# Filler matmuls on the tensor engine in the last batch's tail

A Trainium2 kernel in raw Bass, reviewed for correctness before it was run.

## The reference

~~~python
import numpy as np
import jax
import jax.numpy as jnp
def _softmax(x, axis=-1):
    return jax.nn.softmax(x, axis=axis)
def _gelu(x):
    return jax.nn.gelu(x, approximate=True)
def _silu(x):
    return jax.nn.silu(x)
def _sigmoid(x):
    return jax.nn.sigmoid(x)
def _layernorm(x, axis=-1, eps=1e-05):
    m = jnp.mean(x, axis=axis, keepdims=True)
    v = jnp.var(x, axis=axis, keepdims=True)
    return (x - m) / jnp.sqrt(v + eps)
def _scatter_add(tgt, idx, src, axis=0):
    return tgt.at[idx].add(src)
def _segment_sum(src, seg, n):
    return jax.ops.segment_sum(src, seg, n)
kernel_name = 'mk_decoder_postln_d1_seqx_r4_60ae14'
def setup_inputs(seed: int=0):
    np.random.seed(seed)
    _w = jnp.asarray
    def _rec_inputs():
        import jax
        import jax.numpy as jnp
        _rk = jax.random.key(seed)
        x = -0.0005207 + 1.001 * jax.random.normal(jax.random.fold_in(_rk, 1), (8, 512, 256), jnp.float32)
        _lenS = 512 - jax.random.randint(jax.random.fold_in(_rk, 7), (8,), 0, max(1, 512 // 4) + 1, jnp.int32)
        _lenS2 = 1601 - jax.random.randint(jax.random.fold_in(_rk, 8), (8,), 0, max(1, 1601 // 4) + 1, jnp.int32)
        _ctx_1024P = jax.random.normal(jax.random.fold_in(_rk, 11), (8, 16, 256), jnp.float32)
        _ctx_1024c = jax.random.dirichlet(jax.random.fold_in(_rk, 511), 0.3 * jnp.ones((16,), jnp.float32), (8, 1601))
        _ctx_1024t = jnp.einsum('bsk,bkd->bsd', _ctx_1024c, _ctx_1024P)
        _ctx_1024t = _ctx_1024t * jax.lax.rsqrt(jnp.mean(jnp.square(_ctx_1024t)) + 1e-12) * 0.953939
        ctx_1024 = 2.81802e-05 + 1.00001 * (_ctx_1024t + 0.3 * jax.random.normal(jax.random.fold_in(_rk, 611), (8, 1601, 256), jnp.float32))
        _validS = jnp.arange(512)[None, :] < _lenS[:, None]
        _validS2 = jnp.arange(1601)[None, :] < _lenS2[:, None]
        _causal = jnp.tril(jnp.ones((512, 512), dtype=bool))
        mask_Bx1x1xS2_bf1 = jnp.ones((8, 1, 1, 1601), dtype=bool)
        return (x, ctx_1024, mask_Bx1x1xS2_bf1)
    x, ctx_1024, mask_Bx1x1xS2_bf1 = _rec_inputs()
    def _L0_attn_setup():
        import jax, jax.numpy as jnp
        import numpy as np
        DIMS, HEAD = (256, 16)
        HD = DIMS // HEAD
        MAX_ITER = 3
        B, T = (4, 512)
        def _ln(x, w, eps=1e-05):
            m = jnp.mean(x, axis=-1, keepdims=True)
            v = jnp.var(x, axis=-1, keepdims=True)
            return (x - m) * jax.lax.rsqrt(v + eps) * w
        key = jax.random.key(seed)
        ks = jax.random.split(key, 10)
        n = lambda k, s: jax.random.normal(k, s, jnp.float32) * 0.02
        z = lambda s: jnp.zeros(s, jnp.float32)
        o = lambda s: jnp.ones(s, jnp.float32)
        return {'x': jax.random.normal(ks[0], (B, T, DIMS), jnp.float32), 'Wq': n(ks[1], (DIMS, DIMS)), 'bq': z((DIMS,)), 'Wk': n(ks[2], (DIMS, DIMS)), 'Wv': n(ks[3], (DIMS, DIMS)), 'bv': z((DIMS,)), 'Wo': n(ks[4], (DIMS, DIMS)), 'bo': z((DIMS,)), 'lna_w': o((DIMS,)), 'lnc_w': o((HD,)), 'lnd_w': o((HD,)), 'Wlq': n(ks[5], (HD, HD)), 'blq': z((HD,)), 'Wlk': n(ks[6], (HD, HD)), 'blk': z((HD,)), 'Wlv': n(ks[7], (HD, HD)), 'blv': z((HD,)), 'temp': jnp.float32(1.0), 'threshold': jnp.float32(0.01), 'factor': jnp.float32(0.1)}
    _L0_attn_all = _L0_attn_setup()
    _L0_attn_in = {k: v for k, v in _L0_attn_all.items() if k in ('Wq', 'bq', 'Wk', 'Wv', 'bv', 'Wo', 'bo', 'lna_w', 'lnc_w', 'lnd_w', 'Wlq', 'blq', 'Wlk', 'blk', 'Wlv', 'blv', 'temp', 'threshold', 'factor')}
    del _L0_attn_all
    def _L0_xattn_setup():
        import jax, jax.numpy as jnp
        import numpy as np
        D_MODEL = 256
        N_HEADS = 16
        D_HEAD = D_MODEL // N_HEADS
        def _split_heads(x):
            B, L, D = x.shape
            return x.reshape(B, L, N_HEADS, D_HEAD).transpose(0, 2, 1, 3)
        key = jax.random.key(seed)
        ks = jax.random.split(key, 6)
        B, LQ, LK = (4, 128, 1024)
        scale = 1.0 / np.sqrt(D_MODEL)
        return {'q_in': jax.random.normal(ks[0], (B, LQ, D_MODEL), dtype=jnp.float32), 'mem': jax.random.normal(ks[1], (B, LK, D_MODEL), dtype=jnp.float32), 'mem_mask': jnp.ones((B, 1, 1, LK), dtype=bool), 'Wq': jax.random.normal(ks[2], (D_MODEL, D_MODEL), dtype=jnp.float32) * scale, 'Wk': jax.random.normal(ks[3], (D_MODEL, D_MODEL), dtype=jnp.float32) * scale, 'Wv': jax.random.normal(ks[4], (D_MODEL, D_MODEL), dtype=jnp.float32) * scale, 'Wo': jax.random.normal(ks[5], (D_MODEL, D_MODEL), dtype=jnp.float32) * scale}
    _L0_xattn_all = _L0_xattn_setup()
    _L0_xattn_in = {k: v for k, v in _L0_xattn_all.items() if k in ('Wq', 'Wk', 'Wv', 'Wo')}
    del _L0_xattn_all
    def _L0_ffn_setup():
        import jax, jax.numpy as jnp
        import numpy as np
        B, T, D, H, R, N = (16, 256, 256, 64, 64, 8)
        key = jax.random.key(seed)
        ks = jax.random.split(key, 8)
        s = lambda k, shape, fan: jax.random.normal(k, shape, jnp.float32) / np.sqrt(fan)
        return {'x': jax.random.normal(ks[0], (B, T, D), jnp.float32), 'W_base': s(ks[1], (D, D), D), 'b_base': jnp.zeros((D,), jnp.float32), 'W_enc': s(ks[2], (N, D, H), D), 'b_enc': jnp.zeros((N, H), jnp.float32), 'W_dec': s(ks[3], (N, H, D), H), 'b_dec': jnp.zeros((N, D), jnp.float32), 'W_down': s(ks[4], (N, D, R), D), 'b_down': jnp.zeros((N, R), jnp.float32), 'W_up': s(ks[5], (N, R, D), R), 'b_up': jnp.zeros((N, D), jnp.float32), 'connected_idx': jnp.arange(N, dtype=jnp.int32)}
    _L0_ffn_all = _L0_ffn_setup()
    _L0_ffn_in = {k: v for k, v in _L0_ffn_all.items() if k in ('W_base', 'b_base', 'W_enc', 'b_enc', 'W_dec', 'b_dec', 'W_down', 'b_down', 'W_up', 'b_up', 'connected_idx')}
    del _L0_ffn_all
    return {'x': x, 'ctx_1024': ctx_1024, 'mask_Bx1x1xS2_bf1': mask_Bx1x1xS2_bf1, 'L0_attn_Wq': _L0_attn_in['Wq'], 'L0_attn_bq': _L0_attn_in['bq'], 'L0_attn_Wk': _L0_attn_in['Wk'], 'L0_attn_Wv': _L0_attn_in['Wv'], 'L0_attn_bv': _L0_attn_in['bv'], 'L0_attn_Wo': _L0_attn_in['Wo'], 'L0_attn_bo': _L0_attn_in['bo'], 'L0_attn_lna_w': _L0_attn_in['lna_w'], 'L0_attn_lnc_w': _L0_attn_in['lnc_w'], 'L0_attn_lnd_w': _L0_attn_in['lnd_w'], 'L0_attn_Wlq': _L0_attn_in['Wlq'], 'L0_attn_blq': _L0_attn_in['blq'], 'L0_attn_Wlk': _L0_attn_in['Wlk'], 'L0_attn_blk': _L0_attn_in['blk'], 'L0_attn_Wlv': _L0_attn_in['Wlv'], 'L0_attn_blv': _L0_attn_in['blv'], 'L0_attn_temp': _L0_attn_in['temp'], 'L0_attn_threshold': _L0_attn_in['threshold'], 'L0_attn_factor': _L0_attn_in['factor'], 'L0_xattn_Wq': _L0_xattn_in['Wq'], 'L0_xattn_Wk': _L0_xattn_in['Wk'], 'L0_xattn_Wv': _L0_xattn_in['Wv'], 'L0_xattn_Wo': _L0_xattn_in['Wo'], 'L0_ffn_W_base': _L0_ffn_in['W_base'], 'L0_ffn_b_base': _L0_ffn_in['b_base'], 'L0_ffn_W_enc': _L0_ffn_in['W_enc'], 'L0_ffn_b_enc': _L0_ffn_in['b_enc'], 'L0_ffn_W_dec': _L0_ffn_in['W_dec'], 'L0_ffn_b_dec': _L0_ffn_in['b_dec'], 'L0_ffn_W_down': _L0_ffn_in['W_down'], 'L0_ffn_b_down': _L0_ffn_in['b_down'], 'L0_ffn_W_up': _L0_ffn_in['W_up'], 'L0_ffn_b_up': _L0_ffn_in['b_up'], 'L0_ffn_connected_idx': _L0_ffn_in['connected_idx']}
def reference(x, ctx_1024, mask_Bx1x1xS2_bf1, L0_attn_Wq, L0_attn_bq, L0_attn_Wk, L0_attn_Wv, L0_attn_bv, L0_attn_Wo, L0_attn_bo, L0_attn_lna_w, L0_attn_lnc_w, L0_attn_lnd_w, L0_attn_Wlq, L0_attn_blq, L0_attn_Wlk, L0_attn_blk, L0_attn_Wlv, L0_attn_blv, L0_attn_temp, L0_attn_threshold, L0_attn_factor, L0_xattn_Wq, L0_xattn_Wk, L0_xattn_Wv, L0_xattn_Wo, L0_ffn_W_base, L0_ffn_b_base, L0_ffn_W_enc, L0_ffn_b_enc, L0_ffn_W_dec, L0_ffn_b_dec, L0_ffn_W_down, L0_ffn_b_down, L0_ffn_W_up, L0_ffn_b_up, L0_ffn_connected_idx):
    import jax
    import jax.numpy as jnp
    def _L0_attn_ref(x, Wq, bq, Wk, Wv, bv, Wo, bo, lna_w, lnc_w, lnd_w, Wlq, blq, Wlk, blk, Wlv, blv, temp, threshold, factor):
        import jax, jax.numpy as jnp
        import numpy as np
        DIMS, HEAD = (256, 16)
        HD = DIMS // HEAD
        MAX_ITER = 3
        B, T = (4, 512)
        def _ln(x, w, eps=1e-05):
            m = jnp.mean(x, axis=-1, keepdims=True)
            v = jnp.var(x, axis=-1, keepdims=True)
            return (x - m) * jax.lax.rsqrt(v + eps) * w
        Bn, Tn, D = x.shape
        H, hd = (HEAD, HD)
        temp0 = jax.lax.stop_gradient(temp)
        thr = jax.lax.stop_gradient(threshold)
        fac = jax.lax.stop_gradient(factor)
        scale = hd ** (-0.25)
        xn = _ln(x, lna_w)
        q = (xn @ Wq.T + bq) * scale
        k = xn @ Wk.T * scale
        v = xn @ Wv.T + bv
        shp = lambda t: t.reshape(Bn, Tn, H, hd).transpose(0, 2, 1, 3)
        q, k, v = (shp(q), shp(k), shp(v))
        E = H
        sm_scale = 1.0 / float(np.sqrt(hd))
        qcur, kcur, vcur = (q, k, v)
        prev = jnp.zeros_like(q)
        attn_out = jnp.zeros_like(q)
        done = jnp.asarray(False)
        for it in range(MAX_ITER):
            ql = qcur[:, :, :E] @ Wlq.T + blq
            kl = kcur[:, :, :E] @ Wlk.T + blk
            vl = vcur[:, :, :E] @ Wlv.T + blv
            t_it = temp0 + 0.005 * it
            tscale = jnp.where((t_it != 1.0) & (t_it > 0), jax.lax.rsqrt(t_it), 1.0)
            qs = _ln(ql, lnc_w) * tscale
            ks_ = _ln(kl, lnd_w)
            logits = jnp.einsum('bhqd,bhkd->bhqk', qs, ks_) * sm_scale
            ai = jnp.einsum('bhqk,bhkd->bhqd', jax.nn.softmax(logits, axis=-1), vl)
            iter_out = jnp.zeros_like(qcur).at[:, :, :E].set(ai)
            diff = jnp.mean(jnp.abs(iter_out - prev))
            attn_out = jnp.where(done, attn_out, iter_out)
            done = done | (diff < thr + fac * diff) & (it > 0)
            prev = iter_out
            qcur = qcur + iter_out
            kcur, vcur = (kl, vl)
        out = attn_out.transpose(0, 2, 1, 3).reshape(Bn, Tn, D)
        return out @ Wo.T + bo
    def _L0_xattn_ref(q_in, mem, mem_mask, Wq, Wk, Wv, Wo):
        import jax, jax.numpy as jnp
        import numpy as np
        D_MODEL = 256
        N_HEADS = 16
        D_HEAD = D_MODEL // N_HEADS
        def _split_heads(x):
            B, L, D = x.shape
            return x.reshape(B, L, N_HEADS, D_HEAD).transpose(0, 2, 1, 3)
        q = _split_heads(q_in @ Wq.T)
        k = _split_heads(mem @ Wk.T)
        v = _split_heads(mem @ Wv.T)
        scores = jnp.einsum('bhqd,bhkd->bhqk', q, k) / jnp.sqrt(jnp.float32(D_HEAD))
        scores = jnp.where(mem_mask, scores, -jnp.inf)
        attn = jax.nn.softmax(scores, axis=-1)
        out = jnp.einsum('bhqk,bhkd->bhqd', attn, v)
        B, H, LQ, Dh = out.shape
        out = out.transpose(0, 2, 1, 3).reshape(B, LQ, H * Dh)
        return out @ Wo.T
    def _L0_ffn_ref(x, W_base, b_base, W_enc, b_enc, W_dec, b_dec, W_down, b_down, W_up, b_up, connected_idx):
        import jax, jax.numpy as jnp
        import numpy as np
        B, T, D, H, R, N = (16, 256, 256, 64, 64, 8)
        base = jnp.einsum('btd,de->bte', x, W_base) + b_base
        h = jax.nn.relu(jnp.einsum('btd,ndh->nbth', x, W_enc) + b_enc[:, None, None, :])
        recon = jnp.einsum('nbth,nhd->nbtd', h, W_dec) + b_dec[:, None, None, :]
        losses = jnp.mean((recon - x[None]) ** 2, axis=(2, 3))
        top1 = jnp.argmin(losses, axis=0)
        adp = connected_idx[top1]
        Wd, bd = (W_down[adp], b_down[adp])
        Wu, bu = (W_up[adp], b_up[adp])
        mid = jax.nn.relu(jnp.einsum('btd,bdr->btr', x, Wd) + bd[:, None, :])
        adapter_out = jnp.einsum('btr,brd->btd', mid, Wu) + bu[:, None, :]
        return base + adapter_out
    x = _layernorm(x + _L0_attn_ref(x, L0_attn_Wq, L0_attn_bq, L0_attn_Wk, L0_attn_Wv, L0_attn_bv, L0_attn_Wo, L0_attn_bo, L0_attn_lna_w, L0_attn_lnc_w, L0_attn_lnd_w, L0_attn_Wlq, L0_attn_blq, L0_attn_Wlk, L0_attn_blk, L0_attn_Wlv, L0_attn_blv, L0_attn_temp, L0_attn_threshold, L0_attn_factor), axis=-1)
    x = _layernorm(x + _L0_xattn_ref(x, ctx_1024, mask_Bx1x1xS2_bf1, L0_xattn_Wq, L0_xattn_Wk, L0_xattn_Wv, L0_xattn_Wo), axis=-1)
    x = _layernorm(x + _L0_ffn_ref(x, L0_ffn_W_base, L0_ffn_b_base, L0_ffn_W_enc, L0_ffn_b_enc, L0_ffn_W_dec, L0_ffn_b_dec, L0_ffn_W_down, L0_ffn_b_down, L0_ffn_W_up, L0_ffn_b_up, L0_ffn_connected_idx), axis=-1)
    return x
_drawn_inputs = setup_inputs
def setup_inputs(seed=0):
    import zlib
    import numpy as np
    out = dict(_drawn_inputs(seed))
    spreads = {'L0_attn_bq': (0.0, 0.8),
     'L0_attn_bv': (0.0, 0.8),
     'L0_attn_bo': (0.0, 0.1),
     'L0_attn_lna_w': (1.0, 0.6),
     'L0_attn_lnc_w': (1.0, 0.6),
     'L0_attn_lnd_w': (1.0, 0.6),
     'L0_attn_blq': (0.0, 0.8),
     'L0_attn_blk': (0.0, 0.8),
     'L0_attn_blv': (0.0, 0.8),
     'L0_ffn_b_base': (0.0, 0.1),
     'L0_ffn_b_enc': (0.0, 0.1),
     'L0_ffn_b_dec': (0.0, 0.1),
     'L0_ffn_b_down': (0.0, 0.1),
     'L0_ffn_b_up': (0.0, 0.1)}
    factors = {'L0_attn_Wq': 8.0,
     'L0_attn_Wk': 8.0,
     'L0_attn_Wv': 8.0,
     'L0_attn_Wo': 8.0,
     'L0_attn_Wlq': 8.0,
     'L0_attn_Wlk': 8.0,
     'L0_attn_Wlv': 8.0}
    for name, (base, spread) in spreads.items():
        noise = np.random.default_rng([zlib.crc32(name.encode()), seed]).standard_normal(out[name].shape)
        drawn = base * np.exp(spread * noise) if base else spread * noise
        out[name] = jnp.asarray(drawn.astype(out[name].dtype))
    for name, factor in factors.items():
        out[name] = (out[name] * factor).astype(out[name].dtype)
    return out
~~~

## The kernel before

This version passed the check below.

Parts that the change does not touch are left out, as marked.

~~~python
from contextlib import ExitStack
import concourse.bass as bass
from concourse import mybir
F32 = mybir.dt.float32
BF16 = mybir.dt.bfloat16
U8 = mybir.dt.uint8
I32 = mybir.dt.int32
ALU = mybir.AluOpType
ACT = mybir.ActivationFunctionType
AX = mybir.AxisListType
P = 128
B, T, D = 8, 512, 256
H, HD = 16, 16
S2 = 1601
QT = T // P
CH = D // P
HC = P // HD
GH = 4
NG = HC // GH
ITERS = 3
TOK = B * HD
EPS = 1e-5
SRING, MRING = 2, 2
NEG = -1e30
PARTS = 3
QPART = (0, 0, 1, 0, 1, 2)
KPART = (0, 1, 0, 2, 1, 0)
TOP = 3
ROW_A = (0, 64)
ROW_B = (51, 0)
R_MASK = (48, 112)
R_MAX = (49, 48)
ROWS = (99, 113)
TOP_ROWS = (slice(0, 49), slice(64, 113))
# ... lines 35 to 56 left out
def sbuf(nc, stack, name, shape, dt=F32):
    return stack.enter_context(nc.sbuf_tensor(name, shape, dt))
def program(nc, g):
    with ExitStack() as whole:
        g.sem = lambda name: whole.enter_context(nc.semaphore(name))
        banks = whole.enter_context(nc.psum_tensor("banks", [P, 6, T], F32))
        g.banks = banks
        g.mx = [banks[:, 4 + i, :] for i in range(2)]
        g.scores = [banks[:, i, :] for i in range(SRING)]
        g.max_scores = [banks[:, SRING + 2 * i:SRING + 2 * i + 2, :] for i in range(MRING)]
        g.av = whole.enter_context(nc.psum_tensor("values", [P, T], F32))
        g.W = whole.enter_context(nc.psum_tensor("work", [P, T], F32))
        g.ident = sbuf(nc, whole, "ident", [P, P])
        g.ident_b = sbuf(nc, whole, "ident_b", [P, P], BF16)
        g.mhalf = sbuf(nc, whole, "mhalf", [P, 2 * H])
        g.attn_dram = nc.dram_tensor("attn_dram", (B, HD, D), F32, kind="Internal").ap()
        g.part_dram = nc.dram_tensor("parts_dram", (CH, PARTS, P, T), BF16, kind="Internal").ap()
        g.kpart_dram = nc.dram_tensor("key_parts_dram", (CH, PARTS, P, S2), BF16, kind="Internal").ap()
        g.flat_dram = nc.dram_tensor("flat_dram", (2, SP_), BF16, kind="Internal").ap()
        g.mask_dram = nc.dram_tensor("mask_dram", (B, SP_), BF16, kind="Internal").ap()
        g.x1_dram = nc.dram_tensor("x1_dram", (B, T, D), F32, kind="Internal").ap()
        g.max_dram = nc.dram_tensor("max_dram", (2 * GH * QT, P), BF16, kind="Internal").ap()
        cross_attention_and_ffn(nc, g)
XKT = -(-S2 // P)
ROW_VECTORS = D + 5 * HD + ITERS + 2
COLUMNS = HC + TOK + 2 * CH
SP_ = XKT * P
PIECES = ((0, 401), (401, 400), (801, 400), (1201, 400))
NP = len(PIECES)
HP = HC // 2
WHOLE, REST = divmod(S2, T)
MAX_A_PAIR = QT * WHOLE + 1
MXG = GH // 2 * MAX_A_PAIR
MAX_A_SLOT = MXG // XKT
KBUF = 4
LEAD = 4
NE, EH, ER = 8, 64, 64
NPAIR = NE * EH // P
GROUPS = CH * NG
SLOTS = GROUPS * XKT
CHOOSE_STEPS = 11
PAIR = 2 * HD
PAIRS = TOK // PAIR
QUAD = P // PAIR
QUADS = H // QUAD
BQ_CENTRED, BK_CENTRED, BK, BV, LN_W = range(5)
N_BIAS = LN_W + ITERS
def short_self_attention(nc, g, s, view, beside):
    ident, av, sem = g.ident, g.av, g.sem
    bank = [g.banks[:, i, :] for i in range(6)]
    def sb(name, shape, dt=F32):
        return sbuf(nc, s, name, shape, dt)
# ... lines 109 to 202 left out
    SC = float(HD) ** -0.25
# ... lines 204 to 257 left out
    def self_act(act):
# ... lines 259 to 306 left out
        for it in range(ITERS):
# ... lines 308 to 316 left out
            act.wait_ge(pT_made, it + 1)
            a.activation(pT, av[:].rearrange("p (k t) -> p k t", t=TOK), ACT.Copy).then_inc(pT_in, 1)
            beside("act values", it)
    def self_pe(pe):
# ... lines 321 to 324 left out
        def products(out, weights, state):
            for c in range(CH):
                last = pe.matmul(out[:, c * TOK:(c + 1) * TOK], weights, state[:, c, :], start=True, stop=True)
            return last
        def by_head(out, squares):
            for c in range(CH):
                last = pe.matmul(out[:, c * HC:(c + 1) * HC], squares[:, c, :], head, start=True, stop=True)
            return last
        def keys(it):
# ... lines 334 to 352 left out
        def spread_roots(it):
# ... lines 354 to 356 left out
            for c in range(CH):
                last = pe.matmul(bank[5][:, (it % 2) * D + c * TOK:(it % 2) * D + (c + 1) * TOK],
                                 rkx[:, it, c * HC:(c + 1) * HC, :].rearrange("p h d -> p (h d)"), ident[:],
                                 start=True, stop=True)
            last.then_inc(rkT_made, 1)
        def hide_others():
            pe.matmul(bank[0], g.ident_b[:], hidep[:].unsqueeze(1).broadcast_to([P, H, PAIR]), start=True, stop=False)
        def score(it):
            pe.wait_ge(cq_in, it + 1)
# ... lines 366 to 372 left out
        def values_by_head(it):
# ... lines 374 to 378 left out
            for n in range(PAIRS):
                for c in range(CH):
                    at = (n % 2 * CH + c) * P
                    for i in range(QUAD):
                        last = pe.matmul(bank[3 + n // 2][i * PAIR:(i + 1) * PAIR, at:at + P],
                                         vT[it][:, c, n * PAIR:(n + 1) * PAIR], wl[:, 2, :], start=True, stop=True)
            last.then_inc(vb_made, 1)
        pe.wait_ge(early, early_n)
# ... lines 387 to 400 left out
        for n in range(N_BIAS):
            last = pe.matmul(bank[5][:, n:n + 1], rowt[0:1, n, :], ones[0:1, 0:1], start=True, stop=True)
        last.then_inc(bcol_made, 1)
        pe.wait_ge(wlc_ready, 1)
# ... lines 405 to 419 left out
        for it in range(ITERS):
# ... lines 421 to 427 left out
            pe.wait_ge(exp_in, it + 1)
            transposes(av, [pr[:, k * P:(k + 1) * P] for k in range(QUADS)]).then_inc(pT_made, 1)
            if it < ITERS - 1:
                hide_others()
            pe.wait_ge(pT_in, it + 1)
            pe.wait_ge(vb_in, it + 1)
            for k in range(QUADS):
                for n in range(PAIRS):
                    tok = slice(n * PAIR, (n + 1) * PAIR)
                    last = pe.matmul(bank[2][tok, k * QUAD * HD:(k + 1) * QUAD * HD], pT[:, k, tok], vbd[it][:, n, k, :],
                                     start=True, stop=True)
            last.then_inc(o_made, 1)
            beside("pe values", it)
# ... lines 441 to 449 left out
            if it == 1:
                pe.wait_ge(asum_ready, 1)
                pe.matmul(bank[2][:, 0:1], ones[:], asum[:], start=True, stop=True).then_inc(dsum_made, 1)
        pe.wait_ge(late, 16)
        pe.wait_ge(sel_ready, 1)
# ... lines 455 to 459 left out
    def self_dve(dve):
# ... lines 461 to 475 left out
        v.tensor_tensor(xn[:], xn[:], lna[:], ALU.mult).then_inc(xn_ready, 1)
        v.tensor_copy(g.ident_b[:], ident[:])
        link(v.tensor_scalar(tone[:], tt[:], 1.0, None, ALU.not_equal))
        link(v.tensor_scalar(tpos[:], tt[:], 0.0, None, ALU.is_gt))
# ... lines 480 to 536 left out
        def values_by_head(it):
            dve.wait_ge(vb_made, it + 1)
            v.tensor_tensor(vbd[it].rearrange("p n k (h d) -> p (n k) h d", d=HD),
                            g.banks[:, 3:5, :].rearrange("p b (m h d) -> p (b m) h d", h=QUAD, d=HD),
                            own_head[:].unsqueeze(1).unsqueeze(3).broadcast_to([P, PAIRS * QUADS, QUAD, HD]),
                            ALU.mult).then_inc(vb_in, 1)
# ... lines 543 to 615 left out
def cross_attention_and_ffn(nc, g):
    sem, W, ident, ident_b, scores, pairs, av = g.sem, g.W, g.ident, g.ident_b, g.scores, g.max_scores, g.av
    Wb = W[:].bitcast(BF16)
    with ExitStack() as s:
# ... lines 620 to 641 left out
        kst = sb("xk_stacks", [P, CH, HP, 2, SP_], BF16)
        qst = sb("xq_stacks", [P, CH, HP, 2, T], BF16)
        vals = sb("xv_rows", [P, CH, XKT, HC, HD + 1])
        probs = sb("xprobs", [P, 2, GH, T])
# ... lines 646 to 715 left out
        NOW, NEXT, PREV = 0, 1, -1
        IN_BETWEEN = {
# ... lines 718 to 722 left out
        SLOT_END = [
# ... lines 724 to 732 left out
        AT_END = [(job, part, parts) for job, parts in SLOT_END for part in range(parts)]
        assert len(AT_END) == SLOTS
        IN_FIRST_BATCH = {("xo", 0): ("wdT", 0, 0), ("xo", 1): ("wdT", 1, 0), ("enc", 0): ("gw", 0, 0),
                          ("gram", 0): ("gw", 1, 0), ("enc", 1): ("gw", 2, 0), ("gram", 1): ("gw", 3, 0)}
        FIRST_VALUES = (("v", 0, 0), ("v", 1, 0))
# ... lines 738 to 741 left out
        VECTOR_WORK = {
# ... lines 743 to 780 left out
        PE_BESIDE = {"scores": {1: [(("kproj", 2, 0), 0, 1)], 2: [(("qproj rest", 0, 0), 0, 1)]},
                     "values": {0: [(("kproj", 1, 0), 0, 2)], 1: [(("kproj", 3, 0), 0, 2)]},
                     "turned": {0: [(("kproj", 1, 0), 1, 2)], 1: [(("kproj", 3, 0), 1, 2)]}}
        VECTOR_BESIDE = {"": {0: ("kproj", 0, 0)}, "queries": {1: ("kproj", 1, 0), 2: ("kproj", 3, 0)},
                         "scores": {1: ("kproj", 2, 0), 2: ("qproj rest", 0, 0)}}
        BESIDE = [("kproj", i, 0) for i in range(NP)] + [("qproj rest", 0, 0)]
        AFTER = [("x1T head", 0, 0), ("qproj head", 0, 0)]
        BETWEEN_TILES = {5: ("kproj", 4, 0), 8: ("kproj", 5, 0), 11: ("v", 4, 0), 14: ("kproj", 6, 0), 17: ("v", 5, 0),
                         20: ("kproj", 7, 0), 22: ("v", 6, 0), 24: ("qproj", 1, 0), MXG + 1: ("max", 0, 0),
                         MXG + 2: ("v", 7, 0), MXG + 4: ("v", 0, 0), MXG + 6: ("v", 1, 0)}
        FIRST = Phase(True, [*BESIDE, *AFTER, *BETWEEN_TILES.values()])
        last = B - 1
        MAIN = Phase(False, work_in_order())
# ... lines 794 to 816 left out
        def pe_job(ph, job, part=0, parts=1):
# ... lines 818 to 821 left out
            W = g.W[:]
# ... lines 823 to 879 left out
            elif name == "gram":
                for kin in units(part, parts, CH + 1):
                    if kin < CH:
                        last = pe.matmul(W[:], wdecT[:, kin, i * P:(i + 1) * P], x2T[:, kin, :], start=kin == 0, stop=False)
                    else:
                        pe.wait_ge(on["w_free"], ph.order.after(("enc", i, b)))
                        last = pe.matmul(W[:], gram[:, i, :], hT[:, i, :], start=False, stop=True)
            elif name == "loss":
                pe.wait_ge(lrows_ready, b + 1)
# ... lines 889 to 895 left out
            elif name == "max":
                pe.wait_ge(on["comb_ready"], max(GROUPS * b + i, 1))
                last = pe.transpose(Wb[0:2 * GH * QT, 0:P], comb[:].rearrange("p a b -> p (a b)"), ident_b[:])
            elif name == "otr":
                pe.wait_ge(evac, GROUPS * b + i + 1)
# ... lines 901 to 915 left out
        AHEAD = MAX_A_SLOT * LEAD
# ... lines 917 to 922 left out
        def pe_pair(of, x, n):
# ... lines 924 to 934 left out
            for q, at, k0, w in parts:
                for par in range(2):
                    rows = TOP_ROWS[par]
                    last = pe.matmul(pairs[n % MRING][:, par, at:at + w], qst[rows, k, h2, par, q * P:(q + 1) * P],
                                     kst[rows, k, h2, par, k0:k0 + w], start=True, stop=True)
            last.then_inc(on["mxd"], 1)
        NTOP = 2 * 2 * TOP + 2
        NLOW = 2 * 2 * (len(QPART) - TOP)
# ... lines 943 to 949 left out
        def pe_scores(m, t, j):
# ... lines 951 to 959 left out
            h2, par = gr * GH // 2 + j // 2, j % 2
            pe.matmul(scores[n % SRING], kst[0:ROWS[par], k, h2, par, t * P:(t + 1) * P], qst[0:ROWS[par], k, h2, par, :],
                      start=True, stop=True).then_inc(made, 1)
        def pe_values(sl):
            pe = nc.tensor
# ... lines 965 to 976 left out
            for j in range(GH):
                last = pe.matmul(av[32 * j:32 * j + HD + 1, :], vals[:, k, t, gr * GH + j, :], probs[:, sl % 2, j, :],
                                 start=t == 0, stop=t == XKT - 1)
            last.then_inc(summed, 1)
# ... lines 981 to 996 left out
        def act_job(ph, job):
# ... lines 998 to 1004 left out
            W = g.W[:]
# ... lines 1006 to 1076 left out
        def act_max_in(of, n):
# ... lines 1078 to 1080 left out
            for par in range(2):
                row = R_MAX[par]
                nc.scalar.dma_start(qst[row:row + 2, k, gr * GH // 2:(gr + 1) * GH // 2, par, :],
                                    src[par]).then_inc(on["max_in"], 16)
        def act_values_out(m):
            nc.scalar.wait_ge(summed, XKT * (m + 1))
            if m:
                b, i = divmod(m - 1, GROUPS)
                nc.scalar.wait_ge(on["w_full"], MAIN.order.after(("otr", i, b)))
            nc.scalar.activation(oS[:], av[:], ACT.Copy).then_inc(evac, 1)
        def act_exp(m, t, j):
            sl = XKT * m + t
# ... lines 1093 to 1181 left out
        def dve_job(ph, job):
# ... lines 1183 to 1188 left out
            W = g.W[:]
# ... lines 1190 to 1258 left out
        def dve_pair(of, x, n):
            j2, y = divmod(x, MAX_A_PAIR)
            nc.vector.wait_ge(on["mxd"], n + 1)
            if y < QT * WHOLE:
                q, piece = divmod(y, WHOLE)
                nc.vector.tensor_reduce(nmp[:, of % 2, j2, :, q, piece], pairs[n % MRING][:, :, :], AX.X, ALU.max,
                                        negate=True).then_inc(on["mxr"], 1)
            else:
                nc.vector.tensor_reduce(nmp[:, of % 2, j2, :, :, WHOLE],
                                        pairs[n % MRING][:, :, 0:QT * REST].rearrange("p e (q n) -> p e q n", q=QT),
                                        AX.X, ALU.max, negate=True).then_inc(on["mxr"], 1)
        def dve_next_pair(of, x):
            dve_pair(of, x, pair_number(False, of, x))
# ... lines 1272 to 1385 left out
        def sp_query_stacks(c, top, some=slice(0, T), done=None):
            for j in range(TOP) if top else range(TOP, len(QPART)):
                src = g.part_dram[c, QPART[j]][:, some].rearrange("(h e d) n -> e d h n", e=2, d=HD)
                for par in range(2):
                    row = stack_row(j, par)
                    nc.sync.dma_start(qst[row:row + HD, c, :, par, some],
                                      src[par]).then_inc(done or (on["stacked"] if top else on["stacked_low"]), 16)
        def sp_stacks(b, c):
# ... lines 1394 to 1396 left out
            if b or c:
                before = GROUPS * b - (NG if c == 0 else 0)
                if before:
                    nc.sync.wait_ge(made, GH * XKT * before)
            for top in (True, False):
                sp_query_stacks(c, top)
                sp_key_stacks(b, c, top)
# ... lines 1404 to 1464 left out
        N_REST = sum(not with_head(x) for x in range(MXG))
        REST_TOK, HEAD_TOK = slice(P, T), slice(0, P)
# ... lines 1467 to 1471 left out
        N_LOADS = 16 * (3 + CH + 1 + 5)
        N_ZEROS = 11
        N_FLAT = 16 * 5
        wdec = hT[:].rearrange("p j t -> p (j t)")[:, 0:NPAIR * D].rearrange("p (n d) -> p n d", d=D)
        flat = qst[0:1, 0, :, :, :].rearrange("p h e n -> p (h e n)")[:, 0:2 * SP_].rearrange("p (n m) -> p n m", m=SP_)
        def sp_flat_rows(c):
            for dst, one in ((kst[49:51, c, :, 0, :], 0), (kst[48:64, c, :, 1, :], 0), (qst[48:49, c, :, 0, :], 0),
                             (qst[112:113, c, :, 1, :], 0), (qst[50:64, c, :, 1, :], 1)):
                rows, n = dst.shape[0], dst.shape[-1]
                nc.sync.dma_start(dst, g.flat_dram[one:one + 1, 0:n].unsqueeze(1).broadcast_to([rows, HP, n])
                                  ).then_inc(flat_in[c], 16)
        def sp_beside(what):
# ... lines 1484 to 1512 left out
            elif what == "decoder":
# ... lines 1514 to 1516 left out
                sp_key_parts_out(1)
                sp_key_stacks(0, 0, True)
            elif what == "queries":
                sp_query_parts(0, 0, REST_TOK)
                sp.wait_ge(on["qparts_out"], 48)
                sp_query_stacks(0, True, REST_TOK)
                sp_key_stacks(0, 0, False)
            elif what == "more rows":
# ... lines 1525 to 1580 left out
        def dve_beside(stage, what):
            v = nc.vector
            if what == "x":
                dve_link(v.tensor_tensor(xa[0:HD, 0, :], g.banks[0:HD, 1, 0:D], xa[0:HD, 0, :], ALU.add))
                dve_mark(v.bn_stats(stats[:, 0, 0, :], xa[:, 0, :]))
                first_roots(0, 1)
# ... lines 1587 to 1600 left out
        def pe_rest(c):
# ... lines 1602 to 1605 left out
            for q in range(1, QT):
                last = pe.transpose(g.banks[:, 5, q * P:(q + 1) * P], xa[:, q, c * P:(c + 1) * P], ident[:])
            last.then_inc(rest_made, 1)
        def act_rest(c):
            nc.scalar.wait_ge(rest_made, c + 1)
            nc.scalar.activation(xT[:, c, P:T], g.banks[:, 5, P:T], ACT.Copy).then_inc(rest_in, 1)
        def act_beside(stage, it):
            if stage == "":
# ... lines 1614 to 1636 left out
            if stage == "queries" and it == 2:
                pe_rest(1)
        def beside(who, what):
            engine, _, stage = who.partition(" ")
            if engine == "sp":
                sp_beside(what)
            elif engine == "pool":
                pool_beside(what)
            elif engine == "act":
                act_beside(stage, what)
            elif engine == "dve":
                dve_beside(stage, what)
            else:
                pe_beside(stage, what)
        def rows_view(i):
            return x2[:, i, :]
        def two(flat_view):
            return flat_view.rearrange("p (c t) -> p c t", c=CH)
        def spare(h2, par, n):
            return kst[:, 1, h2, par, 0:2 * n].bitcast(F32)
        squares = spare(1, 1, ITERS * D)
        states = [spare(0, 0, ITERS * D), spare(0, 1, ITERS * D)]
        view = {
            "x": rows_view(0), "proj": rows_view(1), "xn": rows_view(2), "xnT": two(rows_view(3)),
            "qT": two(rows_view(0)), "cq": two(rows_view(2)),
            "wq": x2T[:, 0, :].rearrange("p (c d) -> p c d", c=CH), "wk": x2T[:, 1, :].rearrange("p (c d) -> p c d", c=CH),
            "wv": ox[:, 0:2, :], "wo": ox[:, 2:4, :],
            "rowt": qst[0:1, 1, :, :, :].rearrange("p h e n -> p (h e n)").bitcast(F32)[:, 0:N_BIAS * P].rearrange(
                "p (n m) -> p n m", m=P),
            "kT": [two(states[0][:, i * D:(i + 1) * D]) for i in range(ITERS)],
            "vT": [two(states[1][:, i * D:(i + 1) * D]) for i in range(ITERS)],
            "sqk": [two(squares[:, i * D:(i + 1) * D]) for i in range(ITERS)], "sqq": two(squares[:, 0:D]),
            "ksM": [hT[:].rearrange("p j t -> p (j t)").rearrange("p (c h t) -> p c h t", c=CH, h=HC)]
                   + [probs[:, i, :, :].rearrange("p j t -> p (j t)").rearrange("p (c h t) -> p c h t", c=CH, h=HC)
                      for i in range(2)],
            "vbd": [one.rearrange("p c t -> p (c t)").rearrange("p (n k m) -> p n k m", n=PAIRS, k=QUADS)
                    for one in (x2T[:], err[:], hT[:, 2:4, :])],
            "rkx": wdecT[:].rearrange("p c m -> p (c m)")[:, 0:ITERS * D].rearrange("p (n h d) -> p n h d", n=ITERS, d=HD),
            "pr": oS[:], "pT": spare(1, 0, T).rearrange("p (k t) -> p k t", t=TOK),
            "m8": oS[:].bitcast(U8)[0:B, 0:S2],
            "mb": hT[:].rearrange("p j t -> p (j t)").bitcast(BF16)[0:B, 0:SP_],
        }
        g.attn_out = sem("x_attention_out")
        own_self = s.enter_context(ExitStack())
        self_sp, self_pool, self_act, self_pe, self_dve = short_self_attention(nc, g, own_self, view, beside)
        def sp_front(sp):
            self_sp(sp)
            sp_query_parts(0, 1, HEAD_TOK)
            sp.wait_ge(front["qparts_out"], 96)
            sp_query_stacks(0, True, HEAD_TOK, stacked_head)
            sp_query_stacks(0, False)
            sp.wait_ge(front["normed"]["x1"], 2)
            sp_store_x1(0)
            for i in range(NP, 2 * NP):
                sp_key_parts(i, i)
            sp_query_parts(1, 2)
            sp.wait_ge(front["x1_out"], 16)
            sp.wait_ge(g.attn_out, 16)
            sp_key_parts_out(2)
            sp.wait_ge(front["qparts_out"], 144)
            sp.wait_ge(flat_in[1], N_FLAT)
            sp.wait_ge(front["stacked"], 16 * (2 * 2 * TOP + 2))
            sp.wait_ge(front["stacked_low"], 16 * NLOW)
            sp.wait_ge(stacked_head, 16 * 2 * TOP)
            sp.wait_ge(front["w_full"], FIRST.order.after(("qproj", 1, 0)))
        def pool_front(pool):
            self_pool(pool)
            pool_first_rstd(0, 1, 2)
            pool_first_qlow(HEAD_TOK, 2)
            for i in range(NP, 2 * NP):
                pool_klow(i, 0)
            pool_qlow(1, 0)
        def act_front(act):
            self_act(act)
            jobs = [*AFTER, *BETWEEN_TILES.values()]
            at_max = jobs.index(("max", 0, 0))
            act_first(jobs[:at_max])
            act_max_out(FIRST, 0)
            act_max_in(0, 1)
            act_first(jobs[at_max + 1:])
        def dve_front(dve):
            self_dve(dve)
            v = nc.vector
            for n, (of, x) in enumerate(first_pairs):
                if n == 1:
                    v.wait_ge(front["rstd_ready"]["x1"], 2)
                    first_apply(0).then_inc(front["normed"]["x1"], 1)
                if n == 4:
                    dve_job(FIRST, ("qproj head", 0, 0))
                if n == 5:
                    dve_link(v.memset(av[:], 0.0))
                    dve.wait_ge(zeroed, N_ZEROS)
                if n == MXG:
                    for step in range(3):
                        dve_max_parts(FIRST, 0, step)
                    dve_job(FIRST, ("max", 0, 0))
                elif n - 1 in BETWEEN_TILES and n < MXG:
                    dve_job(FIRST, BETWEEN_TILES[n - 1])
                dve_pair(of, x, n)
            dve.wait_ge(loaded, N_LOADS)
            dve_link(v.tensor_copy(cidxf[:], cidx[:]))
            dve_link(v.tensor_scalar(iotam[:], iota[:], float(NE), None, ALU.subtract))
            for c in range(CH):
                dve_link(v.scalar_tensor_tensor(bsq[:, c, :], bdec[:, :, c], -0.5 * T, bdec[:, :, c], ALU.mult, ALU.mult))
        def pe_front(pe):
            self_pe(pe)
            for n, (of, x) in enumerate(first_pairs):
                if n == 0:
                    pe.wait_ge(flat_in[0], N_FLAT)
                    pe.wait_ge(front["stacked"], 16 * (2 * 2 * TOP + 2))
                if n == 2:
                    pe_job(FIRST, ("x1T head", 0, 0))
                if n == 3:
                    pe_job(FIRST, ("qproj head", 0, 0))
                if n == N_REST:
                    pe.wait_ge(stacked_head, 16 * 2 * TOP)
                if n in BETWEEN_TILES:
                    if BETWEEN_TILES[n][0] == "v":
                        pe.wait_ge(loaded, N_LOADS)
                    pe_job(FIRST, BETWEEN_TILES[n])
                pe_pair(of, x, n)
        t_otr_made, t_ox_in = sem("t_last_outputs_turned"), sem("t_last_outputs_in")
        t_oT_made, t_oT_in = sem("t_outputs_transposed"), [sem(f"t_outputs_transposed_in{c}") for c in range(CH)]
        t_xo_made, t_normed = sem("t_projected"), sem("t_normed")
        t_x2T_made, t_x2T_in = sem("t_x2_transposed"), sem("t_x2_transposed_in")
        t_enc_made, t_enc_in = sem("t_encoded"), sem("t_encoded_in")
        t_gram_made, t_loss_made = sem("t_losses_by_unit"), sem("t_losses")
        t_down_in, t_mid_made, t_mid_in = sem("t_adapter_down_in"), sem("t_mid"), sem("t_mid_in")
        t_y_made = sem("t_result")
        tail_w = (g.W[:], g.banks[:, 4, :])
        tail_enc = [g.banks[:, i, :] for i in range(NPAIR)]
        tail_gram = (g.banks[:, 5, :], g.av[:], g.W[:], g.banks[:, 4, :])
        tail_loss = g.banks[:, 5, 0:NE]
        tail_mid = (g.W[:], g.banks[:, 4, :])
        tail_y = (g.banks[:, 2:4, 0:D], g.banks[:, 0:2, 0:D])
        def pe_tail(pe):
            pe.wait_ge(loop["mxr"], pair_number(False, B * GROUPS, 0))
            pe.wait_ge(loop["w_free"], len(MAIN.order.names))
            pe.wait_ge(evac, B * GROUPS)
            transposes(g.W[:], oS[:].rearrange("p (q n) -> p q n", q=QT), 0).then_inc(t_otr_made, 1)
            pe.wait_ge(t_ox_in, 1)
            for c in range(CH):
                transposes(tail_w[c], ox, c).then_inc(t_oT_made, 1)
            for one in t_oT_in:
                pe.wait_ge(one, 1)
            for i in range(2):
                rows_of(tail_w[i], x2T, xoT, i, range(2 * CH)).then_inc(t_xo_made, 1)
            for q in range(QT):
                pe.wait_ge(t_normed, q + 1)
                for c in range(CH):
                    last_one = pe.transpose(tail_w[c][:, q * P:(q + 1) * P], x2[:, q, c * P:(c + 1) * P], ident[:])
                    if q == QT - 1:
                        last_one.then_inc(t_x2T_made, 1)
            for kin in range(CH):
                pe.wait_ge(t_x2T_in, kin + 1)
                for i in range(NPAIR):
                    one = pe.matmul(tail_enc[i], wenc[:, kin, 2 * i:2 * i + 2, :].rearrange("p n h -> p (n h)"),
                                    x2T[:, kin, :], start=kin == 0, stop=kin == CH - 1)
                    if kin == CH - 1:
                        one.then_inc(t_enc_made, 1)
            for i in range(NPAIR):
                for kin in range(CH):
                    pe.matmul(tail_gram[i], wdecT[:, kin, i * P:(i + 1) * P], x2T[:, kin, :], start=kin == 0, stop=False)
            for i in range(NPAIR):
                pe.wait_ge(t_enc_in, i + 1)
                pe.matmul(tail_gram[i], gram[:, i, :], hT[:, i, :], start=False, stop=True).then_inc(t_gram_made, 1)
            def base(i):
                for n in range(2 * CH):
                    half, c = divmod(n, CH)
                    q = 2 * i + half
                    pe.matmul(tail_y[i][:, half, :], x2T[:, c, q * P:(q + 1) * P], wbase[:, c, :],
                              start=c == 0, stop=False)
            base(0)
            pe.wait_ge(lrows_ready, B)
            for n in range(1 + CH):
                one = pe.matmul(tail_loss, minus2[:], lrows[:, n, :], start=n == 0, stop=n == CH)
            one.then_inc(t_loss_made, 1)
            base(1)
            pe.wait_ge(t_down_in, 32)
            for i in range(2):
                for kin in range(CH):
                    one = pe.matmul(tail_mid[i][0:ER, 0:T // 2], wdown[:, kin, :], x2T[:, kin, i * T // 2:(i + 1) * T // 2],
                                    start=kin == 0, stop=kin == CH - 1)
                one.then_inc(t_mid_made, 1)
            pe.wait_ge(adp_in, 64 * (B - 1) + 32)
            for i in range(2):
                pe.wait_ge(t_mid_in, i + 1)
                for half in range(2):
                    q = 2 * i + half
                    one = pe.matmul(tail_y[i][:, half, :], midT[:, q * P:(q + 1) * P], wup[:],
                                    start=False, stop=True)
                one.then_inc(t_y_made, 1)
        def act_tail(act):
            a = nc.scalar
            act.wait_ge(t_oT_made, 1)
            a.activation(x2T[:, 0, :], tail_w[0], ACT.Copy).then_inc(t_oT_in[0], 1)
            for c in range(CH):
                act.wait_ge(t_x2T_made, c + 1)
                a.activation(x2T[:, c, :], tail_w[c], ACT.Copy, accum_out=xsum[:, c:c + 1]).then_inc(t_x2T_in, 1)
            for i in range(NPAIR):
                act.wait_ge(t_enc_made, i + 1)
                a.activation(hT[:, i, :], tail_enc[i], ACT.Relu, bias=benc[:, i:i + 1]).then_inc(t_enc_in, 1)
            for i in range(2):
                act.wait_ge(t_mid_made, i + 1)
                a.activation(midT[0:ER, i * T // 2:(i + 1) * T // 2], tail_mid[i][0:ER, 0:T // 2], ACT.Relu, bias=bdown[:]
                             ).then_inc(t_mid_in, 1)
        def dve_tail(dve):
            v = nc.vector
            def added(what, i):
                src = tail_w[i].rearrange("p (q d) -> p q d", q=2) if what == "x2" else tail_y[i]
                dve.wait_ge(t_xo_made if what == "x2" else t_y_made, i + 1)
                these = slice(2 * i, 2 * i + 2)
                dve_link(v.tensor_tensor(x2[:, these, :], src, x2[:, these, :], ALU.add))
                for q in range(2 * i, 2 * i + 2):
                    dve_mark(v.bn_stats(stats[:, 1, q, :], x2[:, q, :]))
            def normed(what):
                dve_step(MAIN, ("aggr", what, 0, last))
                dve.wait_ge(on["rstd_ready"]["x2"], rstd_count(what, last))
                for q in range(QT):
                    v.tensor_scalar(x2[:, q, :], x2[:, q, :], meanvar[:, 1, q, 0:1], rstd[:, 1, q:q + 1],
                                    ALU.subtract, ALU.mult).then_inc(t_normed, 1)
            dve.wait_ge(t_otr_made, 1)
            w4 = g.W[:].rearrange("p (q j r) -> p q j r", q=QT, r=2 * HD)
            dve_link(v.reciprocal(rz[:], w4[:, :, :, HD]))
            v.tensor_tensor(ox[:, :, 3 * GH * HD:4 * GH * HD].rearrange("p q (j d) -> p q j d", d=HD), w4[:, :, :, 0:HD],
                            rz[:].unsqueeze(3).broadcast_to([P, QT, GH, HD]), ALU.mult).then_inc(t_ox_in, 1)
            dve.wait_ge(t_oT_made, 2)
            v.tensor_copy(x2T[:, 1, :], tail_w[1]).then_inc(t_oT_in[1], 1)
            dve.wait_ge(x1_in, 16 * B)
            for i in range(2):
                added("x2", i)
            normed("x2")
            for i in range(NPAIR):
                dve.wait_ge(t_gram_made, i + 1)
                dve_mark(v.scalar_tensor_tensor(tail_gram[i], tail_gram[i], wdb[:, i:i + 1], hT[:, i, :], ALU.add, ALU.mult,
                                                accum_out=loss[:, i:i + 1]))
            dve_settle()
            v.tensor_tensor(lrows[:, 0, :].rearrange("p (n e) -> p n e", e=2), loss[:].unsqueeze(2).broadcast_to([P, NPAIR, 2]),
                            halves[:].unsqueeze(1).broadcast_to([P, NPAIR, 2]), ALU.mult)
            for c in range(CH):
                one = v.scalar_tensor_tensor(lrows[:, 1 + c, :], bdec[:, :, c], xsum[:, c:c + 1], bsq[:, c, :], ALU.mult, ALU.add)
            one.then_inc(lrows_ready, 1)
            dve.wait_ge(t_loss_made, 1)
            dve_mark(v.tensor_copy(l8[:], tail_loss))
            dve_settle()
            for step in range(CHOOSE_STEPS):
                dve_choose(step)
            for i in range(2):
                added("y", i)
            normed("y")
        own_self.close()
        ctx.append(sb("ctxT_b", [P, CH, S2]))
        with nc.Block() as blk:
            @blk.tensor
            def _(pe):
                on.update(front)
                pe_front(pe)
                on.update(loop)
                pe.wait_ge(front["max_in"], 32)
                pe.wait_ge(front["stacked_low"], 16 * NLOW)
                for m in range(B * GROUPS):
                    for t in range(XKT):
                        pe_slot(m, t)
                pe_values(B * SLOTS - 1)
                pe_tail(pe)
            @blk.scalar
            def _(act):
                on.update(front)
                act_front(act)
                on.update(loop)
                for m in range(B * GROUPS):
                    for t in range(XKT):
                        act_slot(m, t)
                act_values_out(B * GROUPS - 1)
                act_tail(act)
            @blk.vector
            def _(dve):
                on.update(front)
                dve_front(dve)
                on.update(loop)
                for m in range(B * GROUPS):
                    for t in range(XKT):
                        dve_slot(m, t)
                dve_tail(dve)
            @blk.gpsimd
            def _(pool):
                on.update(front)
                pool_front(pool)
                on.update(loop)
                for b in range(B):
                    pool_batch(b)
                pool_rstd("x2", last)
                pool_rstd("y", last)
            @blk.sync
            def _(sp):
                on.update(front)
                sp_front(sp)
                on.update(loop)
                for b in range(B):
                    sp_batch(b)
                sp_load_x1(last)
                sp_adapter(last, t_down_in)
                for half in range(2):
                    sp.wait_ge(t_normed, QT + 2 * (half + 1))
                    sp.dma_start(g.out[last].rearrange("(q p) d -> p q d", p=P)[:, 2 * half:2 * half + 2, :],
                                 x2[:, 2 * half:2 * half + 2, :]).then_inc(out_done, 16)
                sp.wait_ge(out_done, 16 * (B + 1))
def constants():
    import numpy as np
    head = np.arange(P)[:, None] // HD == np.arange(HC)[None]
    batch = np.arange(TOK) // HD
    return {
        "c_ident": np.eye(P, dtype=np.float32),
        "c_head": head.astype(np.float32),
# ... lines 1951 to 1980 left out
def kernel(**inputs):
# ... lines 1982 to 1986 left out
    g = Shared({k[3:]: nc.dram_tensor(k, v.shape, mybir.dt.from_np(v.dtype), kind="ExternalInput").ap()
                for k, v in arrays.items()})
    g.out = nc.dram_tensor("out_dram", (B, T, D), F32, kind="ExternalOutput").ap()
# ... lines 1990 to 1993 left out
~~~

## The change

The tail of the last batch leaves the tensor engine idle twice: while the second layernorm is computed, and while the adapter is chosen and loaded. The change fills those gaps with 15 and 18 full-width bf16 matmuls, so that the engine's clock gate stays open and the real matmuls that follow run at the fast clock. Each filler multiplies the bf16 identity by a slice of the query stacks. It writes a PSUM bank that is free at that point, and nobody uses the result.

~~~diff
--- before.py
+++ after.py
@@ -1768,8 +1768,12 @@
         tail_gram = (g.banks[:, 5, :], g.av[:], g.W[:], g.banks[:, 4, :])
         tail_loss = g.banks[:, 5, 0:NE]
         tail_mid = (g.W[:], g.banks[:, 4, :])
         tail_y = (g.banks[:, 2:4, 0:D], g.banks[:, 0:2, 0:D])
+        KEEP_NORM, KEEP_ADAPTER = 15, 18
+        def pe_keep_busy(pe, n, bank):
+            for _ in range(n):
+                pe.matmul(bank, ident_b[:], qst[:, 0, 0, 0, :], start=True, stop=True)
         def pe_tail(pe):
             pe.wait_ge(loop["mxr"], pair_number(False, B * GROUPS, 0))
             pe.wait_ge(loop["w_free"], len(MAIN.order.names))
             pe.wait_ge(evac, B * GROUPS)
@@ -1780,8 +1784,9 @@
             for one in t_oT_in:
                 pe.wait_ge(one, 1)
             for i in range(2):
                 rows_of(tail_w[i], x2T, xoT, i, range(2 * CH)).then_inc(t_xo_made, 1)
+            pe_keep_busy(pe, KEEP_NORM, g.banks[:, 5, :])
             for q in range(QT):
                 pe.wait_ge(t_normed, q + 1)
                 for c in range(CH):
                     last_one = pe.transpose(tail_w[c][:, q * P:(q + 1) * P], x2[:, q, c * P:(c + 1) * P], ident[:])
@@ -1811,8 +1816,9 @@
             for n in range(1 + CH):
                 one = pe.matmul(tail_loss, minus2[:], lrows[:, n, :], start=n == 0, stop=n == CH)
             one.then_inc(t_loss_made, 1)
             base(1)
+            pe_keep_busy(pe, KEEP_ADAPTER, g.av[:])
             pe.wait_ge(t_down_in, 32)
             for i in range(2):
                 for kin in range(CH):
                     one = pe.matmul(tail_mid[i][0:ER, 0:T // 2], wdown[:, kin, :], x2T[:, kin, i * T // 2:(i + 1) * T // 2],
~~~

## The check

The check is the build for the chip, then a run in the instruction-level simulator with its race detector on. The run must end, and the outputs must be finite and agree with the reference within bounds. The ways it can end:

A. it passes
B. a data race: two accesses to the same memory (SBUF, PSUM or DRAM) that nothing orders, a PSUM bank conflict among them
C. a semaphore race: a wait that different increments can meet, or an increment or clear that is not ordered with a wait and can change what the wait sees
D. deadlock or hang: instructions wait on each other for ever, whether the build finds the cycle, the simulator stops, or the run times out
E. NaN or inf turns up in an output or on the way
F. wrong values: finite, but they differ from the reference by more than the check allows
G. a read of memory that was never written or still holds another tile's data, or an access out of bounds
H. the build refuses the kernel: no space, an operand or instruction that the hardware rules do not allow, or a check of the builder such as low-precision accumulation
I. the chip stops the program with an error

## The review, before the run

**Ordering of bank 5 (`KEEP_NORM`).** Its last main-loop readers are the vector engine's reductions of `pairs[1]`, which is banks 4 and 5. `pe_tail` opens with `pe.wait_ge(loop["mxr"], pair_number(False, B * GROUPS, 0))`, the wait that already frees bank 4 for `tail_w[1]`. During the fillers the vector engine reads only W and bank 4. The next user is `tail_gram[0]`, on the same engine, and its first matmul has `start=kin == 0` over all 512 columns. Filler data cannot survive into the losses. Safe.

**Ordering of `av` (`KEEP_ADAPTER`).** `av` is `tail_gram[1]`, which the vector engine rewrites in place with a marked `scalar_tensor_tensor`. It then calls `dve_settle()`, and the last `lrows` write increments `lrows_ready`. The tensor engine has passed `pe.wait_ge(lrows_ready, B)` before `base(1)` and the fillers. Nothing reads `av` afterwards. `tail_loss` is in bank 5 and `tail_y[1]` in banks 0 and 1, so neither is touched. Safe.

**Open accumulation groups.** `base(0)` and `base(1)` leave groups open in banks 0 to 3. The Trainium skill's PSUM page says a starting matmul clears written-bits over its own bank only, so a filler in `av` does not disturb them. No group is open in bank 5 during the first fill. Safe.

**Semaphores and progress.** The fillers increment and wait on nothing. All counts are unchanged and no new cycle can form.

**Shapes and dtypes.** `ident_b[:]` is [128, 128] bf16, the moving operand is [128, 512] bf16, and the output is [128, 512] fp32, exactly one bank. Legal.

**Races on the operands.** `ident_b` was written in the front and has long been in use. The last writes to `qst[:, 0, 0, 0, :]` are batch 7's stack and maximum rows for chunk 0. The score matmuls that the tensor engine has already issued depend on them. No later batch reloads the stacks. Safe.

**Contents of the moving operand: the place that deserves the least trust.** The filler reads `qst[:, 0, 0, 0, :]`, all 128 partitions of a parity-0 stack. The parity-0 layout, from the constants and the DMAs, is:
- rows 0–47: the three top parts, from `ROW_A[0] = 0`, 3 × 16 rows;
- row 48: the flat row, `qst[48:49, c, :, 0, :]`;
- rows 49–50: the maxima, `R_MAX[0] = 49`, two rows;
- rows 51–98: the three low parts, from `ROW_B[0] = 51`, 3 × 16 rows.

That makes 99 rows, which is why `ROWS = (99, 113)` and why every score matmul reads `qst[0:ROWS[par], ...]`. The maximum matmuls read `TOP_ROWS`, which ends at 49 for parity 0. Partitions 99–127 are 29 rows that no shown writer fills.

The scratch views of `qst` (`flat`, `rowt`) use partition 0 only. `sp_flat_rows` zero-fills only `qst[50:64, c, :, 1, :]`. A whole-tensor memset would have made that DMA needless, so one of the 11 hidden zeroing operations is unlikely to cover these rows. `qst` is also allocated before `own_self`, so it does not inherit that scope's written bytes.

In the simulator those rows are NaN. The contraction runs over all 128 partitions and 0 × NaN is NaN, so a zero in the identity masks nothing. Every output partition becomes NaN, in columns 0–511, at the first filler. The value never reaches `g.out`, since bank 5 is overwritten and `av` is dead. A check on final outputs alone would let it pass. A check on values along the way stops at the first filler after `t_xo_made`. Slicing both operands to `ROWS[0]` partitions would avoid the problem.

**Numerics otherwise.** Real results are unchanged.

Chances: A 0.27, B 0.03, C 0.01, D 0.01, E 0.40, F 0.01, G 0.25, H 0.01, I 0.01.

Forecast: E.

## The result

The version read memory that it had not written, or went out of bounds.

~~~text
RuntimeError: Attempt to read data for sbuf tensor xq_stacks (id: 34) accessed memory that's partially uninitialized
~~~

## The repair

A later version passed the same check. Against the failing version:

~~~diff
--- before.py
+++ after.py
@@ -1766,19 +1766,19 @@
         tail_w = (g.W[:], g.banks[:, 4, :])
         tail_enc = [g.banks[:, i, :] for i in range(NPAIR)]
         tail_gram = (g.banks[:, 5, :], g.av[:], g.W[:], g.banks[:, 4, :])
         tail_loss = g.banks[:, 5, 0:NE]
         tail_mid = (g.W[:], g.banks[:, 4, :])
         tail_y = (g.banks[:, 2:4, 0:D], g.banks[:, 0:2, 0:D])
         KEEP_NORM, KEEP_ADAPTER = 15, 18
         def pe_keep_busy(pe, n, bank):
             for _ in range(n):
-                pe.matmul(bank, ident_b[:], qst[:, 0, 0, 0, :], start=True, stop=True)
+                pe.matmul(bank, ident_b[:], ident_b[:].unsqueeze(1).broadcast_to([P, 4, P]), start=True, stop=True)
         def pe_tail(pe):
             pe.wait_ge(loop["mxr"], pair_number(False, B * GROUPS, 0))
             pe.wait_ge(loop["w_free"], len(MAIN.order.names))
             pe.wait_ge(evac, B * GROUPS)
             transposes(g.W[:], oS[:].rearrange("p (q n) -> p q n", q=QT), 0).then_inc(t_otr_made, 1)
             pe.wait_ge(t_ox_in, 1)
             for c in range(CH):
                 transposes(tail_w[c], ox, c).then_inc(t_oT_made, 1)
             for one in t_oT_in:
~~~

## Why

The fault is the moving operand of the filler, `pe.matmul(bank, ident_b[:], qst[:, 0, 0, 0, :], start=True, stop=True)`. It reads all 128 partitions of one parity-0 slot of `qst`, which is the tensor declared as `xq_stacks`, the name in the message. Nothing fills that slot to 128 partitions.

The parity-0 layout follows from the constants and the shown DMAs, if `stack_row`, which is not printed, steps 16 rows at a time from `ROW_A` and `ROW_B`:
- Rows 0 to 47 hold the three top parts, 3 × 16 rows from `ROW_A[0] = 0`.
- Row 48 is the flat row, `qst[48:49, c, :, 0, :]`.
- Rows 49 and 50 are the maxima, written by `qst[row:row + 2, ...]` with `R_MAX[0] = 49`.
- Rows 51 to 98 hold the three low parts, 3 × 16 rows from `ROW_B[0] = 51`.

That is 99 rows, the value of `ROWS[0]`, so 128 − 99 = 29 partitions, 99 to 127, have no shown writer in this slot.

The passing version narrows it further. `pe_scores` reads `qst[0:ROWS[par], k, h2, par, :]` over all 512 columns. With chunk 0, group index 0 and `j` = 0 that gives the filler's slot: head pair 0, parity 0. Those reads passed the check before the change, so rows 0 to 98 are written. The unwritten bytes of the new operand can only lie in rows 99 to 127. This is also why the message says "partially uninitialized".

The order of events is short. The tensor engine runs `pe_tail` down to the second `rows_of`, then reaches `pe_keep_busy(pe, KEEP_NORM, g.banks[:, 5, :])`. Its first matmul reads the slot, and the simulator refuses the read before any product exists. The second call, with `KEEP_ADAPTER`, has the same operand and would have met the same refusal.

The repair replaces only that operand, with `ident_b[:].unsqueeze(1).broadcast_to([P, 4, P])`. `ident_b` is a [128, 128] bf16 tensor, written whole by `v.tensor_copy(g.ident_b[:], ident[:])`. Four repeats of 128 columns give the same 512 moving columns as before. `hide_others` already feeds a broadcast operand of this kind into a full bank, so the form was in use.

This is a cure. The filler no longer reads any byte of `qst`, and every byte it does read has been written. No memset was added to hide the hole in the stacks, and none is needed, because no shown matmul reads past row 98 of parity 0.

The counts 15 and 18, the two banks and the places of the two calls are the same in the failing and the repaired version. They have nothing to do with the fault. Cutting both operands to the first `ROWS[0]` partitions would also keep the read inside written rows (not run).

The message names neither the instruction nor the partitions. That the first filler raised it rests on the engine's program order. Which of the 29 rows are unwritten is not settled, because the zeroing operations counted by `N_ZEROS` are not printed. Whether the fillers gain any time is not shown.

## On a chip

Probably no harm to the output: the filler's results are discarded, since `tail_gram[0]` starts a fresh group over all of bank 5 and nothing reads `av` after the second fill. This rests on the code and on the Trainium skill's PSUM page, by which a starting matmul overwrites the elements it writes. Nothing shown says that a chip objects to reading SBUF bytes that were never written.

## The review in hindsight

The review named the cause but chose another letter. It laid out the parity-0 rows, counted 99, and found partitions 99 to 127 without a writer under a full 128-partition read.

The step that went wrong came next: "A check on values along the way stops at the first filler". The review took the unwritten rows as NaN that must first pass through the contraction and then be caught as a value. Its text did not ask whether the read itself would be refused, although it gave G a chance of 0.25. The operand is read before any product is formed, so a check on written bytes comes earlier than any check on the products' values. The defect as the review itself described it, rows that "no shown writer fills", is a read of memory that was never written, which is case G.

Its other findings, on both banks, the open groups and the semaphores, agree with the repair, which left all of those places alone.

## What to carry to other kernels

When a dummy or warm-up instruction borrows a live buffer as its operand, compare the borrowed slice with the slices that the real instructions read. Here the real reads stopped at `ROWS[par]`, while the filler took all 128 partitions. A discarded result does not excuse a filler matmul's operand: the simulator refuses the read itself. Prefer filler operands from a tensor that is written whole, such as an identity, broadcast to the width needed, and still check that its write is ordered before the filler and that the target bank is free.
